# A change to a kernel

A Trainium2 kernel in Tile. Each change is traced through the code before it is run; then its result is given, and at the end why.

## The inputs

From the reference program:

~~~python
kernel_name = 'mk_conv_attn_hybrid_d2_conv_nhwc256_2e4f96'
~~~

The reference program's inputs, by name, type and shape:

~~~text
x: float32 [8, 56, 56, 256]
L0_conv_qkv_w: float32 [768, 256]
L0_conv_qkv_b: float32 [768]
L0_conv_lepe_w: float32 [256, 1, 3, 3]
L0_conv_lepe_b: float32 [256]
L0_conv_out_w: float32 [256, 256]
L0_conv_out_b: float32 [256]
L1_attn_Wq: float32 [256, 256]
L1_attn_bq: float32 [256]
L1_attn_Wk: float32 [256, 256]
L1_attn_bk: float32 [256]
L1_attn_Wv: float32 [256, 256]
L1_attn_bv: float32 [256]
L1_ffn_U_i: float32 [256, 256]
L1_ffn_V_i: float32 [256, 256]
L1_ffn_b_i: float32 [256]
L1_ffn_U_f: float32 [256, 256]
L1_ffn_V_f: float32 [256, 256]
L1_ffn_b_f: float32 [256]
L1_ffn_U_c: float32 [256, 256]
L1_ffn_V_c: float32 [256, 256]
L1_ffn_b_c: float32 [256]
L1_ffn_U_o: float32 [256, 256]
L1_ffn_V_o: float32 [256, 256]
L1_ffn_b_o: float32 [256]
~~~

## The kernel

This version passes the check below.

~~~python
from contextlib import ExitStack
import concourse.bass as bass
import concourse.tile as tile
from concourse import mybir
from concourse._compat import with_exitstack
from concourse.masks import make_identity
F32 = mybir.dt.float32
U32 = mybir.dt.uint32
AF = mybir.ActivationFunctionType
ALU = mybir.AluOpType
AX = mybir.AxisListType
PSUM = bass.MemoryType.PSUM
DRAM = bass.MemoryType.DRAM
SP = mybir.EngineType.SP
P = 128
C = 256
NWIN = 7
R = 8
W = NWIN * R
S = R * R
NREG = NWIN * NWIN
ROW = NWIN * S
N = NREG * S
HD = C // 8
TOPK = 4
KEYS = TOPK * S
ROUNDS = KEYS // 8 // 8
QB = 112
NQB = ROW // QB
NBLK = N // QB
HALO = 3
KB = QB + 2 * HALO
LINES = ROW + 2 * W
LEAD = QB + HALO
TB = 16
PRIORITY = 3000
GATES = 3
J = 4
UJ = C // J
GJ = GATES * UJ
SCALE = 1.0 / 16.0
REPLACED = -3.0e38
MASKED = -1.0e30
def _rsqrt(nc, out, var, eps, mhalf):
    nc.gpsimd.tensor_scalar(out, var, eps, None, ALU.add)
    nc.gpsimd.tensor_tensor(out, out, mhalf, ALU.pow)
def _halve(nc, t, views):
    for v in views:
        for g in (0, 2):
            w = v.rearrange("p (j g u) -> p j g u", g=GATES, u=UJ)[:, :, g, :]
            nc.vector.tensor_scalar(w, w, 0.5, None, ALU.mult)
@with_exitstack
def _layers(ctx: ExitStack, tc, a, out):
    x, xt, xh = a["x"], a["xt"], a["xh"]
    nc = tc.nc
    nb = x.shape[0]
    const = ctx.enter_context(tc.tile_pool(name="const", bufs=1))
    images_p = ctx.enter_context(tc.tile_pool(name="images", bufs=nb))
    rowp = ctx.enter_context(tc.tile_pool(name="row", bufs=2))
    keep = ctx.enter_context(tc.tile_pool(name="keep", bufs=2))
    one = ctx.enter_context(tc.tile_pool(name="one", bufs=1))
    work = ctx.enter_context(tc.tile_pool(name="work", bufs=3))
    two = ctx.enter_context(tc.tile_pool(name="two", bufs=2))
    small = ctx.enter_context(tc.tile_pool(name="small", bufs=6))
    image = ctx.enter_context(tc.tile_pool(name="image", bufs=1))
    rwork = ctx.enter_context(tc.tile_pool(name="r_work", bufs=3))
    dram = ctx.enter_context(tc.tile_pool(name="dram", bufs=1, space=DRAM))
    ps_sc = ctx.enter_context(tc.tile_pool(name="ps_sc", bufs=2, space=PSUM))
    ps_pt = ctx.enter_context(tc.tile_pool(name="ps_pt", bufs=1, space=PSUM))
    ps_av = ctx.enter_context(tc.tile_pool(name="ps_av", bufs=1, space=PSUM))
    ps_mm = ctx.enter_context(tc.tile_pool(name="ps_mm", bufs=2, space=PSUM))
    ps_r = ctx.enter_context(tc.tile_pool(name="ps_r", bufs=1, space=PSUM))
    def bank():
        return ps_mm.tile([P, 512], F32, name="mm")
    ident = const.tile([P, P + 32], F32, name="ident")
    nc.gpsimd.memset(ident, 0.0)
    make_identity(nc, ident[:, :P])
    mhalf = const.tile([P, NQB + 1], F32, name="mhalf")
    nc.vector.memset(mhalf, -0.5)
    grp = const.tile([P, P], F32, name="grp")
    nc.gpsimd.memset(grp, 0.125)
    for mult, base, step in ((1, 0, -8), (-1, 7, 8)):
        nc.gpsimd.affine_select(
            out=grp, in_=grp, compare_op=ALU.is_ge, fill=0.0, base=base,
            pattern=[[step, P // 8], [0, 8]], channel_multiplier=mult,
        )
    mask = const.tile([QB, 3, KB], F32, name="mask")
    nc.gpsimd.memset(mask, 0.0)
    for v in range(3):
        bounds = [(-1, 0, 1), (1, 2 * HALO, -1)]
        if v == 0:
            bounds.append((0, -HALO, 1))
        if v == 2:
            bounds.append((0, KB - HALO - 1, -1))
        for mult, base, step in bounds:
            nc.gpsimd.affine_select(
                out=mask[:, v, :], in_=mask[:, v, :], compare_op=ALU.is_ge, fill=MASKED,
                base=base, pattern=[[step, KB]], channel_multiplier=mult,
            )
    def load(name, shape, src):
        t = const.tile(shape, F32, name=name)
        nc.sync.dma_start(t, src)
        return t
    w0 = load("w0", [P, 2, 3 * C], a["w0t"].rearrange("(k p) o -> p k o", p=P))
    b0 = load("b0", [P, 6], a["b0c"])
    cw = load("cw", [P, 2, 9], a["lepe_w"].rearrange("(k p) t -> p k t", p=P))
    cb = load("cb", [P, 2], a["lepe_b"])
    wo = load("wo", [P, 2, C], a["wot"].rearrange("(k p) o -> p k o", p=P))
    w1 = load("w1", [P, 2, 3 * C], a["w1t"].rearrange("(k p) o -> p k o", p=P))
    b1 = load("b1", [P, 4], a["b1c"])
    wu = load("wu", [P, 2, GATES * C], a["ut"].rearrange("(k p) o -> p k o", p=P))
    bv0 = load("bv0", [QB, C], a["bv0"].to_broadcast((QB, C)))
    bo = load("bo", [QB, C], a["bo"].to_broadcast((QB, C)))
    bv1 = load("bv1", [KB, C], a["bv1"].to_broadcast((KB, C)))
    bu = load("bu", [QB, GATES * C], a["br"].to_broadcast((QB, GATES * C)))
    _halve(nc, wu, [wu[:, k, :] for k in range(2)])
    _halve(nc, bu, [bu])
    diag = const.tile([P, 2, 9, P], F32, name="diag")
    for k in range(2):
        for t in range(9):
            nc.vector.tensor_scalar(diag[:, k, t, :], ident[:, :P], cw[:, k, t : t + 1], None, ALU.mult)
    def norm_and_route(b, im):
        def chunk(p):
            xc = two.tile([P, 2, ROW], F32, name="xchunk")
            nc.sync.dma_start(
                xc, xt[b, :, p * ROW : (p + 1) * ROW].rearrange("(k q) s -> q k s", k=2)
            )
            return xc
        def stats(p):
            if p == 0:
                im["st"] = image.tile([P, 2, NWIN, 6], F32, name="gst")
                im["pool"] = image.tile([P, 2, NREG], F32, name="pool")
            xc = chunk(p)
            for k in range(2):
                nc.vector.bn_stats(im["st"][:, k, p, :], xc[:, k, :])
            nc.vector.tensor_reduce(
                im["pool"][:, :, p * NWIN : (p + 1) * NWIN],
                xc.rearrange("p k (n s) -> p k n s", s=S), AX.X, ALU.add,
            )
        def groups():
            st = im["st"]
            mv = image.tile([P, 2, 2], F32, name="gmv")
            for k in range(2):
                nc.vector.bn_aggr(mv[:, k, :], st[:, k].rearrange("p j s -> p (j s)"))
            im["gm"] = gm = images_p.tile([P, 2, 2], F32, name="gm")
            pm = bank()
            nc.tensor.matmul(pm[:, 0:2], grp, mv[:, :, 0], start=True, stop=True)
            nc.vector.tensor_copy(gm[:, 0, :], pm[:, 0:2])
            d = image.tile([P, 2], F32, name="gd")
            nc.vector.tensor_tensor(d, mv[:, :, 0], gm[:, 0, :], ALU.subtract)
            nc.vector.tensor_tensor(d, d, d, ALU.mult)
            nc.vector.tensor_tensor(d, d, mv[:, :, 1], ALU.add)
            pv = bank()
            nc.tensor.matmul(pv[:, 0:2], grp, d, start=True, stop=True)
            nc.vector.tensor_copy(gm[:, 1, :], pv[:, 0:2])
            im["rs"] = rs = images_p.tile([P, 2], F32, name="grs")
            _rsqrt(nc, rs, gm[:, 1, :], 1e-5, mhalf[:, 0:2])
        def route():
            pool = im["pool"]
            nc.vector.tensor_scalar(pool, pool, 1.0 / S, None, ALU.mult)
            normalize(im, pool)
            qk = image.tile([P, 4, NREG], F32, name="qkr")
            for m in range(4):
                pr = bank()
                for k in range(2):
                    nc.tensor.matmul(
                        pr[:, :NREG], w0[:, k, m * P : (m + 1) * P], pool[:, k, :],
                        start=(k == 0), stop=(k == 1),
                    )
                nc.scalar.activation(
                    qk[:, m, :], pr[:, :NREG], AF.Identity, bias=b0[:, m : m + 1]
                )
            pa = bank()
            for k in range(2):
                nc.tensor.matmul(
                    pa[:NREG, :NREG], qk[:, k, :], qk[:, 2 + k, :],
                    start=(k == 0), stop=(k == 1),
                )
            ar = image.tile([NREG, NREG], F32, name="ar")
            nc.vector.tensor_copy(ar, pa[:NREG, :NREG])
            top = image.tile([NREG, 8], F32, name="atop")
            im["idx"] = idx = images_p.tile([NREG, 8], U32, name="aidx")
            nc.vector.max(top, ar)
            nc.vector.max_index(idx, top, ar)
            im["kd"] = dram.tile([NREG, P, 2 * S], F32, name=f"kd{b}")
            im["vd"] = dram.tile([N, C], F32, name=f"vd{b}")
        def keys_values(p):
            xn = chunk(p)
            normalize(im, xn)
            ks = two.tile([P, NWIN, 2, S], F32, name="ks")
            for m in range(2):
                pk = bank()
                for k in range(2):
                    nc.tensor.matmul(
                        pk[:, :ROW], w0[:, k, C + m * P : C + (m + 1) * P],
                        xn[:, k, :], start=(k == 0), stop=(k == 1),
                    )
                nc.scalar.activation(
                    ks[:, :, m, :], pk[:, :ROW].rearrange("p (q s) -> p q s", s=S),
                    AF.Identity, bias=b0[:, 2 + m : 3 + m],
                )
            nc.sync.dma_start(
                im["kd"][p * NWIN : (p + 1) * NWIN].rearrange("q p s -> p q s"),
                ks.rearrange("p q k s -> p q (k s)"),
            )
            for i in range(NQB):
                pv = bank()
                for k in range(2):
                    nc.tensor.matmul(
                        pv[:QB, :C], xn[:, k, i * QB : (i + 1) * QB], w0[:, k, 2 * C :],
                        start=(k == 0), stop=(k == 1),
                    )
                vs = two.tile([QB, C], F32, name="vs")
                nc.scalar.copy(vs, pv[:QB, :C])
                nc.gpsimd.tensor_tensor(vs, vs, bv0, ALU.add)
                t0 = p * ROW + i * QB
                nc.sync.dma_start(im["vd"][t0 : t0 + QB], vs)
        return (
            [lambda p=p: stats(p) for p in range(NWIN)]
            + [groups, route]
            + [lambda p=p: keys_values(p) for p in range(NWIN)]
        )
    def normalize(im, t):
        for k in range(2):
            nc.vector.tensor_scalar(
                t[:, k, :], t[:, k, :], im["gm"][:, 0, k : k + 1], im["rs"][:, k : k + 1],
                ALU.subtract, ALU.mult,
            )
    def queries_and_lepe(b, p, im, row):
        def queries():
            row["xn"] = xn = one.tile([P, 2, LINES], F32, name="xn")
            nc.sync.dma_start(xn, xh[b, p].rearrange("(k q) s -> q k s", k=2))
            normalize(im, xn)
            row["q"] = q = rowp.tile([P, 2, ROW], F32, name="q")
            for m in range(2):
                pq = bank()
                for k in range(2):
                    nc.tensor.matmul(
                        pq[:, :ROW], w0[:, k, m * P : (m + 1) * P],
                        xn[:, k, :ROW], start=(k == 0), stop=(k == 1),
                    )
                nc.scalar.activation(
                    q[:, m, :], pq[:, :ROW], AF.Identity, bias=b0[:, m : m + 1]
                )
            row["v"] = v = rowp.tile([P, 2, R + 2, W + 2], F32, name="v")
            nc.gpsimd.memset(v[:, :, :, 0:1], 0.0)
            nc.gpsimd.memset(v[:, :, :, W + 1 :], 0.0)
            if p == 0:
                nc.gpsimd.memset(v[:, :, 0, 1 : W + 1], 0.0)
            if p == NWIN - 1:
                nc.gpsimd.memset(v[:, :, R + 1, 1 : W + 1], 0.0)
            row["sum"] = keep.tile([P, 2, R, W], F32, name="sum")
        def values(m):
            xn, v = row["xn"], row["v"]
            wv = w0[:, :, 2 * C + m * P : 2 * C + (m + 1) * P]
            bv = b0[:, 4 + m : 5 + m]
            pv = bank()
            for k in range(2):
                nc.tensor.matmul(
                    pv[:, :ROW], wv[:, k, :], xn[:, k, :ROW],
                    start=(k == 0), stop=(k == 1),
                )
            nc.scalar.activation(
                v[:, m, 1 : R + 1, 1 : W + 1].rearrange("p r (q s) -> p q r s", s=R),
                pv[:, :ROW].rearrange("p (q r s) -> p q r s", r=R, s=R),
                AF.Identity, bias=bv,
            )
            for near, lo, to in ((p - 1, ROW, 0), (p + 1, ROW + W, R + 1)):
                if not 0 <= near < NWIN:
                    continue
                ph = bank()
                for k in range(2):
                    nc.tensor.matmul(
                        ph[:, :W], wv[:, k, :], xn[:, k, lo : lo + W],
                        start=(k == 0), stop=(k == 1),
                    )
                nc.scalar.activation(v[:, m, to, 1 : W + 1], ph[:, :W], AF.Identity, bias=bv)
        def convolve(m):
            pl = bank()
            for t in range(9):
                nc.tensor.matmul(
                    pl[:, :ROW], diag[:, m, t, :],
                    row["v"][:, m, t // 3 : t // 3 + R, t % 3 : t % 3 + W],
                    start=(t == 0), stop=(t == 8),
                )
            nc.scalar.activation(
                row["sum"][:, m].rearrange("p r w -> p (r w)"), pl[:, :ROW], AF.Identity,
                bias=cb[:, m : m + 1],
            )
        return [
            queries,
            lambda: values(0),
            lambda: values(1),
            lambda: convolve(0),
            lambda: convolve(1),
        ]
    def region(n, qi, im, row):
        _, regs = nc.values_load_multi_w_load_instructions(
            im["idx"][n : n + 1, 0:TOPK], engines=[SP], min_val=0, max_val=NREG - 1,
            skip_runtime_bounds_check_because="max_index returns places in 49 columns",
        )
        kg = work.tile([P, TOPK, 2, S], F32, name="kg")
        vg = work.tile([P, 2, C], F32, name="vg")
        for j, reg in enumerate(regs):
            nc.sync.dma_start(
                kg[:, j].rearrange("p k s -> p (k s)"),
                im["kd"][bass.ds(reg, 1)].rearrange("o p s -> p (o s)"),
            )
            nc.sync.dma_start(
                vg[(j % 2) * S : (j % 2 + 1) * S, j // 2, :], im["vd"][bass.ds(reg * S, S), :]
            )
        av = ps_av.tile([P, 2, S], F32, name="av")
        for g in range(4):
            rows = slice(g * HD, (g + 1) * HD)
            sc = ps_sc.tile([P, KEYS], F32, name="sc")
            for k in range(2):
                nc.tensor.matmul(
                    sc[k * S : (k + 1) * S, :], row["q"][rows, k, qi * S : (qi + 1) * S],
                    kg[rows, :, k, :], start=True, stop=True,
                )
            top = small.tile([P, ROUNDS, 8], F32, name="top")
            left = work.tile([P, KEYS], F32, name="left")
            src = sc
            for r in range(ROUNDS):
                nc.vector.max(top[:, r, :], src)
                nc.vector.match_replace(left, top[:, r, :], src, REPLACED)
                src = left
            nmax = small.tile([P, 1], F32, name="nmax")
            nc.gpsimd.tensor_scalar(nmax, top[:, 0, 0:1], -SCALE, None, ALU.mult)
            pe = work.tile([P, KEYS], F32, name="pe")
            nc.scalar.activation(pe, sc, AF.Exp, bias=nmax, scale=SCALE)
            tot = small.tile([P, 1], F32, name="tot")
            nc.vector.scalar_tensor_tensor(
                pe, left, REPLACED, pe, ALU.is_equal, ALU.mult, accum_out=tot
            )
            inv = small.tile([P, 1], F32, name="inv")
            nc.vector.reciprocal(inv, tot)
            nc.scalar.activation(pe, pe, AF.Copy, scale=inv)
            pt = ps_pt.tile([P, 2, P], F32, name="pt")
            for jj in range(2):
                nc.tensor.transpose(pt[:, jj, :], pe[:, jj * P : (jj + 1) * P], ident[:, :P])
            pts = work.tile([P, 2, P], F32, name="pts")
            nc.scalar.copy(pts, pt)
            for k in range(2):
                for jj in range(2):
                    nc.tensor.matmul(
                        av[rows, k, :], vg[:, jj, k * P + g * HD : k * P + (g + 1) * HD],
                        pts[:, jj, k * S : (k + 1) * S], start=(jj == 0), stop=(jj == 1),
                    )
        def add():
            cols = slice(qi * R, (qi + 1) * R)
            nc.vector.tensor_tensor(
                row["sum"][:, :, :, cols], av.rearrange("p k (r s) -> p k r s", s=R),
                row["sum"][:, :, :, cols], ALU.add,
            )
        return add
    def layer_norm(i, src, mv, rs):
        xl = two.tile([QB, C], F32, name="xln")
        nc.vector.tensor_scalar(
            xl, src, mv[:, i, 0:1], rs[:, i : i + 1], ALU.subtract, ALU.mult
        )
        pt = bank()
        for k in range(2):
            nc.tensor.transpose(
                pt[:, k * QB : (k + 1) * QB], xl[:, k * P : (k + 1) * P], ident[:QB, :QB]
            )
        return pt[:, : 2 * QB].rearrange("p (k t) -> p k t", t=QB)
    def project(b, p, im, row):
        def begin():
            row["x1"] = x1 = keep.tile([QB, NQB, C], F32, name="x1")
            row["xc"] = keep.tile([P, 2, LEAD + ROW + HALO], F32, name="xc")
            row["st"] = small.tile([QB, NQB, 6], F32, name="st")
            row["mv"] = small.tile([QB, NQB, 2], F32, name="mv")
            nc.sync.dma_start(
                x1, x[b, p * ROW : (p + 1) * ROW, :].rearrange("(i t) c -> t i c", t=QB)
            )
            for i in range(NQB):
                nc.gpsimd.tensor_tensor(x1[:, i, :], x1[:, i, :], bo, ALU.add)
        def block(i):
            x1, st, mv = row["x1"], row["st"], row["mv"]
            po = bank()
            for k in range(2):
                nc.tensor.matmul(
                    po[:QB, :C],
                    row["sum"][:, k].rearrange("p r w -> p (r w)")[:, i * QB : (i + 1) * QB],
                    wo[:, k, :], start=(k == 0), stop=(k == 1),
                )
            nc.vector.tensor_tensor(x1[:, i, :], po[:QB, :C], x1[:, i, :], ALU.add)
            nc.vector.bn_stats(st[:, i, :], x1[:, i, :])
            nc.vector.bn_aggr(mv[:, i, :], st[:, i, :])
        def end():
            x1, xc, mv = row["x1"], row["xc"], row["mv"]
            rs = small.tile([QB, NQB], F32, name="rs")
            _rsqrt(nc, rs, mv[:, :, 1], 1e-5, mhalf[:QB, :NQB])
            for i in range(NQB):
                nc.scalar.copy(
                    xc[:, :, LEAD + i * QB : LEAD + (i + 1) * QB],
                    layer_norm(i, x1[:, i, :], mv, rs),
                )
            if p == 0:
                nc.gpsimd.memset(xc[:, :, LEAD - HALO : LEAD], 0.0)
            else:
                nc.gpsimd.tensor_copy(xc[:, :, :LEAD], im["xl"])
            if p == NWIN - 1:
                nc.gpsimd.memset(xc[:, :, LEAD + ROW :], 0.0)
            else:
                im["xl"] = images_p.tile([P, 2, LEAD], F32, name="xl")
                nc.gpsimd.tensor_copy(im["xl"], xc[:, :, ROW : ROW + LEAD])
        return [begin] + [lambda i=i: block(i) for i in range(NQB)] + [end]
    def window_attention(b, p, im, row):
        lo = 0 if p else 1
        hi = NQB + 1 if p == NWIN - 1 else NQB
        def queries_keys():
            xc = row["xc"]
            c0, c1 = lo * QB, hi * QB + 2 * HALO
            row["q1"] = q1 = one.tile([P, 2, LEAD + ROW], F32, name="q1")
            row["k1"] = k1 = one.tile([P, 2, LEAD + ROW + HALO], F32, name="k1")
            for off, t, a0, a1 in ((0, q1, c0 + HALO, c1 - HALO), (2, k1, c0, c1)):
                for m in range(2):
                    for f in range(a0, a1, 512):
                        g = min(f + 512, a1)
                        pq = bank()
                        for k in range(2):
                            nc.tensor.matmul(
                                pq[:, : g - f], w1[:, k, (off + m) * P : (off + m + 1) * P],
                                xc[:, k, f:g], start=(k == 0), stop=(k == 1),
                            )
                        nc.scalar.activation(
                            t[:, m, f:g], pq[:, : g - f], AF.Identity,
                            bias=b1[:, off + m : off + m + 1],
                        )
            row["t2"] = one.tile([QB, NQB + 1, C], F32, name="t2")
            row["st2"] = small.tile([QB, NQB + 1, 6], F32, name="st2")
            row["mv2"] = small.tile([QB, NQB + 1, 2], F32, name="mv2")
        def block(i):
            xc, to = row["xc"], row["t2"]
            x1 = row["x1"][:, i - 1, :] if i else im["x1l"]
            n = NQB * p + i - 1
            pv = bank()
            for k in range(2):
                nc.tensor.matmul(
                    pv[:KB, :C], xc[:, k, i * QB : i * QB + KB], w1[:, k, 2 * C :],
                    start=(k == 0), stop=(k == 1),
                )
            v1 = two.tile([KB, C], F32, name="v1")
            nc.scalar.copy(v1, pv[:KB, :C])
            nc.gpsimd.tensor_tensor(v1, v1, bv1, ALU.add)
            ps = bank()
            for k in range(2):
                nc.tensor.matmul(
                    ps[:QB, :KB], row["q1"][:, k, HALO + i * QB : HALO + (i + 1) * QB],
                    row["k1"][:, k, i * QB : i * QB + KB], start=(k == 0), stop=(k == 1),
                )
            s1 = two.tile([QB, KB], F32, name="s1")
            nc.vector.scalar_tensor_tensor(
                s1, ps[:QB, :KB], SCALE, mask[:, 0 if n == 0 else 2 if n == NBLK - 1 else 1, :],
                ALU.mult, ALU.add,
            )
            nmax = small.tile([QB, 1], F32, name="nmax1")
            nc.vector.tensor_reduce(nmax, s1, AX.X, ALU.max, negate=True)
            tot = small.tile([QB, 1], F32, name="tot1")
            nc.scalar.activation(s1, s1, AF.Exp, bias=nmax, accum_out=tot)
            inv = small.tile([QB, 1], F32, name="inv1")
            nc.vector.reciprocal(inv, tot)
            pt = bank()
            nc.tensor.transpose(pt[:KB, :QB], s1, ident[:QB, :QB])
            p1 = two.tile([KB, QB], F32, name="p1")
            nc.scalar.copy(p1, pt[:KB, :QB])
            po = bank()
            nc.tensor.matmul(po[:QB, :C], p1, v1, start=True, stop=True)
            nc.vector.scalar_tensor_tensor(
                to[:, i, :], po[:QB, :C], inv, x1, ALU.mult, ALU.add
            )
            nc.vector.bn_stats(row["st2"][:, i, :], to[:, i, :])
            nc.vector.bn_aggr(row["mv2"][:, i, :], row["st2"][:, i, :])
        def begin_gates():
            row["rs2"] = small.tile([QB, NQB + 1], F32, name="rs2")
            _rsqrt(
                nc, row["rs2"][:, lo:hi], row["mv2"][:, lo:hi, 1], 1e-5, mhalf[:QB, lo:hi]
            )
            for i in range(lo, hi):
                n = NQB * p + i - 1
                nc.sync.dma_start(t2[n][:, b, :], row["t2"][:, i, :])
            if p < NWIN - 1:
                im["x1l"] = images_p.tile([QB, C], F32, name="x1l")
                nc.gpsimd.tensor_copy(im["x1l"], row["x1"][:, NQB - 1, :])
        def gates(i):
            xl = two.tile([P, 2, QB], F32, name="xlT")
            nc.scalar.copy(xl, layer_norm(i, row["t2"][:, i, :], row["mv2"], row["rs2"]))
            gs = two.tile([QB, GATES * C], F32, name="gs")
            for f, g in ((0, 2 * C), (2 * C, 3 * C)):
                pg = bank()
                for k in range(2):
                    nc.tensor.matmul(
                        pg[:QB, : g - f], xl[:, k, :], wu[:, k, f:g],
                        start=(k == 0), stop=(k == 1),
                    )
                nc.scalar.copy(gs[:, f:g], pg[:QB, : g - f])
            nc.gpsimd.tensor_tensor(gs, gs, bu, ALU.add)
            nc.sync.dma_start(xg[NQB * p + i - 1][:, b, :], gs)
        return (
            [queries_keys]
            + [lambda i=i: block(i) for i in range(lo, hi)]
            + [begin_gates]
            + [lambda i=i: gates(i) for i in range(lo, hi)]
        )
    t2 = [dram.tile([QB, nb, C], F32, name=f"t2d{n}") for n in range(NBLK)]
    xg = [dram.tile([QB, nb, GATES * C], F32, name=f"xgd{n}") for n in range(NBLK)]
    V = load("r_v", [P, 2, GATES * C], a["vt"].rearrange("k p m -> p k m"))
    _halve(nc, V, [V[:, k, :] for k in range(2)])
    nc.vector.tensor_scalar(V, V, 0.5, None, ALU.mult)
    state = {
        "h": const.tile([P, 2, 1, nb], F32, name="r_h0"),
        "hc": const.tile([P, 2, nb], F32, name="r_hc0"),
    }
    for t in state.values():
        nc.vector.memset(t, 0.0)
    state["h"] = state["h"][:, :, 0, :]
    def compact(t):
        return t.rearrange("p (c x) -> p c x", x=32)[:, :, :nb]
    def recurrence(blk):
        n, lo = divmod(blk * TB, QB)
        own = {}
        def begin():
            own["gin"] = gin = rwork.tile([P, GATES * C], F32, name="r_gin", bufs=2)
            own["res"] = res = rwork.tile([P, C], F32, name="r_res", bufs=2)
            own["hs"] = rwork.tile([P, 2, TB, nb], F32, name="r_hs", bufs=2)
            nc.sync.dma_start(gin, xg[n][lo : lo + TB].rearrange("t b g -> (t b) g"))
            nc.sync.dma_start(res, t2[n][lo : lo + TB].rearrange("t b g -> (t b) g"))
        def step(t):
            gin, hs, h, hc = own["gin"], own["hs"], state["h"], state["hc"]
            pic = ps_r.tile([P, 2 * UJ], F32, name="r_pic")
            po = ps_r.tile([P, UJ], F32, name="r_po")
            parts = ((pic, 0, 2 * UJ), (po, 2 * UJ, UJ))
            for to, f, w in parts:
                for j in range(J):
                    nc.tensor.matmul(
                        to[32 * j : 32 * j + 32, :], ident[:, nb * t : nb * t + 32],
                        gin[:, j * GJ + f : j * GJ + f + w],
                        start=True, stop=False, skip_group_check=True,
                    )
            for to, f, w in parts:
                for k in range(2):
                    for j in range(J):
                        nc.tensor.matmul(
                            to[32 * j : 32 * j + nb, :], h[:, k, :],
                            V[:, k, j * GJ + f : j * GJ + f + w],
                            start=False, stop=(k == 1), skip_group_check=True,
                        )
            tic = rwork.tile([P, 2 * UJ], F32, name="r_tic")
            nc.vector.transpose(tic, pic)
            ig = rwork.tile([P, 4, nb], F32, name="r_ig")
            nc.scalar.activation(ig, compact(tic), AF.Tanh)
            to_ = rwork.tile([P, UJ], F32, name="r_to")
            nc.vector.transpose(to_, po)
            og = rwork.tile([P, 2, nb], F32, name="r_og")
            nc.scalar.activation(og, compact(to_), AF.Tanh)
            m = rwork.tile([P, 2, nb], F32, name="r_m")
            nc.vector.scalar_tensor_tensor(
                m, ig[:, 0:2, :], 1.0, ig[:, 2:4, :], ALU.add, ALU.mult
            )
            c = rwork.tile([P, 2, nb], F32, name="r_c")
            nc.vector.scalar_tensor_tensor(c, hc, 0.5, m, ALU.mult, ALU.add)
            tch = rwork.tile([P, 2, nb], F32, name="r_tc")
            nc.scalar.activation(tch, c, AF.Tanh, scale=0.5)
            hn = hs[:, :, t, :]
            nc.vector.scalar_tensor_tensor(hn, og, 1.0, tch, ALU.add, ALU.mult)
            state["h"] = hn
            state["hc"] = hc = rwork.tile([P, 2, nb], F32, name="r_hc")
            nc.gpsimd.tensor_tensor(hc, hn, c, ALU.mult)
        def end():
            hs, res = own["hs"], own["res"]
            pt = bank()[:, : 2 * P].rearrange("p (k q) -> p k q", k=2)
            r = res.rearrange("p (j k u) -> p k j u", j=J, k=2)
            for k in range(2):
                nc.tensor.transpose(
                    pt[:, k, :], hs[:, k].rearrange("p t b -> p (t b)"), ident[:, :P]
                )
            for k in range(2):
                nc.vector.scalar_tensor_tensor(
                    r[:, k], pt[:, k, :].rearrange("p (j u) -> p j u", j=J), 0.5, r[:, k],
                    ALU.mult, ALU.add,
                )
            nc.sync.dma_start(
                out[:, blk * TB : (blk + 1) * TB, :].rearrange("b t c -> t b c"), res
            )
        return [begin] + [lambda t=t: step(t) for t in range(TB)] + [end]
    rows = [(b, p) for p in range(NWIN) for b in range(nb)]
    images = [{} for _ in range(nb)]
    state_of = [{} for _ in rows]
    def after(g):
        b, p = rows[g]
        im, row = images[b], state_of[g]
        return project(b, p, im, row) + window_attention(b, p, im, row)
    steps = []
    ready = 0
    def advance(n):
        with tc.high_priority(offset=PRIORITY):
            for s in steps[:n]:
                s()
        del steps[:n]
    norm = norm_and_route(0, images[0])
    for s in norm + queries_and_lepe(0, 0, images[0], state_of[0]):
        s()
    add = None
    for g, (b, p) in enumerate(rows):
        todo = after(g - 1) if g else []
        if p == 0 and b + 1 < nb:
            todo += norm_and_route(b + 1, images[b + 1])
        if g + 1 < len(rows):
            nb_, np_ = rows[g + 1]
            todo += queries_and_lepe(nb_, np_, images[nb_], state_of[g + 1])
        if p and b == 1:
            blocks = (NQB * p - 1) * QB // TB
            for k in range(ready, blocks):
                steps += recurrence(k)
            ready = blocks
            rate = -(-len(steps) // (NWIN * nb))
        for qi in range(NWIN):
            done = region(p * NWIN + qi, qi, images[b], state_of[g])
            if add is not None:
                add()
            add = done
            n = -(-len(todo) // (NWIN - qi))
            for s in todo[:n]:
                s()
            todo = todo[n:]
            if steps:
                advance(rate)
    add()
    for s in after(len(rows) - 1):
        s()
    for k in range(ready, N // TB):
        steps += recurrence(k)
    advance(len(steps))
def _body(tc, a, out):
    _layers(tc, a, out)
def _layout(i):
    import numpy as np
    i = {k: np.asarray(v) for k, v in i.items()}
    x = i["x"]
    b = x.shape[0]
    regions = x.reshape(b, NWIN, R, NWIN, R, C).transpose(0, 5, 1, 3, 2, 4)
    u, v, bg = (
        np.stack([np.atleast_2d(i[f"L1_ffn_{n}_{g}"]) for g in "ico"], 1) for n in "UVb"
    )
    u, v, bg = (
        w.reshape(-1, GATES, J, UJ).transpose(0, 2, 1, 3).reshape(-1, GATES * C)
        for w in (u, v, bg)
    )
    v = v.reshape(J, 2, 32, GATES * C).transpose(1, 0, 2, 3).reshape(2, P, GATES * C)
    cm = x.transpose(0, 3, 1, 2)
    xh = np.zeros((b, NWIN, C, LINES), np.float32)
    xh[..., :ROW] = regions.reshape(b, C, NWIN, ROW).transpose(0, 2, 1, 3)
    for p in range(NWIN):
        if p:
            xh[:, p, :, ROW : ROW + W] = cm[:, :, p * R - 1, :]
        if p < NWIN - 1:
            xh[:, p, :, ROW + W :] = cm[:, :, (p + 1) * R, :]
    a = {
        "xt": regions.reshape(b, C, N),
        "xh": xh,
        "x": x.reshape(b, N, C),
        "w0t": i["L0_conv_qkv_w"].T,
        "b0c": i["L0_conv_qkv_b"].reshape(6, P).T,
        "bv0": i["L0_conv_qkv_b"][None, 2 * C :],
        "lepe_w": i["L0_conv_lepe_w"].reshape(C, 9),
        "lepe_b": i["L0_conv_lepe_b"].reshape(2, P).T,
        "wot": i["L0_conv_out_w"].T,
        "bo": i["L0_conv_out_b"][None],
        "w1t": np.concatenate([i["L1_attn_W" + n].T for n in "qkv"], 1),
        "b1c": np.concatenate([i["L1_attn_bq"], i["L1_attn_bk"]]).reshape(4, P).T,
        "bv1": i["L1_attn_bv"][None],
        "ut": u,
        "vt": v,
        "br": bg,
    }
    return {k: np.ascontiguousarray(v) for k, v in a.items()}
def kernel(**inputs):
    import concourse.bacc as bacc
    from concourse.bass_utils import run_bass_kernel_spmd
    arrays = _layout(inputs)
    nc = bacc.Bacc("TRN2", target_bir_lowering=False, num_devices=1)
    aps = {
        n: nc.dram_tensor(n, v.shape, mybir.dt.from_np(v.dtype), kind="ExternalInput").ap()
        for n, v in arrays.items()
    }
    out = nc.dram_tensor("out", arrays["x"].shape, F32, kind="ExternalOutput").ap()
    with tile.TileContext(nc) as tc:
        _body(tc, aps, out)
    r = run_bass_kernel_spmd(nc, [arrays], core_ids=[0])
    return r.results[0]["out"].reshape(inputs["x"].shape)
~~~

## The check

Each version is built for the chip and then run in the instruction-level simulator with its race detector on. The run must end, and the outputs must be finite and agree with the reference within bounds. A version can fail by a data race, a semaphore race, a deadlock, NaN or inf, wrong values, a read of memory that it has not written, or a refusal by the build. The simulator fills memory that was never written with NaN and refuses most reads of bytes that still belong to an earlier tile. Tile gives a tile its slot at its first write; tiles of one tag take their slots in the order in which the code first writes them, while other ready work may be reordered; a deadlock over slots is found when the kernel is built. The race detector takes semaphore waits and drains, with what follows from them, as order. Queue order serves between TensorE's matmuls and transposes, except in the row-tile case below; on another engine it does not order a compute instruction's write after an earlier compute instruction's read, whatever the distance. It also counts as data races, when nothing orders them, two engines on one PSUM bank and 32-partition quadrant, reads included; two matmuls from different row tiles of one tiling mode into one bank and quadrant; and two Pool instructions in which different Q7 cores both read or both write the same 16 partitions, the cores being counted from each operand's start partition. A wait on an engine's compute instruction covers its earlier compute instructions. Most reads of SBUF or PSUM bytes last written under another tensor's name are refused, padding included.

## Change 1, to the kernel above

~~~diff
--- before.py
+++ after.py
@@ -33,6 +33,8 @@
 LINES = ROW + 2 * W
 LEAD = QB + HALO
 TB = 16
+XB = 8
+SLOTS = 4
 PRIORITY = 3000
 GATES = 3
 J = 4
@@ -72,9 +74,8 @@
     ps_r = ctx.enter_context(tc.tile_pool(name="ps_r", bufs=1, space=PSUM))
     def bank():
         return ps_mm.tile([P, 512], F32, name="mm")
-    ident = const.tile([P, P + 32], F32, name="ident")
-    nc.gpsimd.memset(ident, 0.0)
-    make_identity(nc, ident[:, :P])
+    ident = const.tile([P, P], F32, name="ident")
+    make_identity(nc, ident)
     mhalf = const.tile([P, NQB + 1], F32, name="mhalf")
     nc.vector.memset(mhalf, -0.5)
     grp = const.tile([P, P], F32, name="grp")
@@ -118,7 +119,7 @@
     diag = const.tile([P, 2, 9, P], F32, name="diag")
     for k in range(2):
         for t in range(9):
-            nc.vector.tensor_scalar(diag[:, k, t, :], ident[:, :P], cw[:, k, t : t + 1], None, ALU.mult)
+            nc.vector.tensor_scalar(diag[:, k, t, :], ident, cw[:, k, t : t + 1], None, ALU.mult)
     def norm_and_route(b, im):
         def chunk(p):
             xc = two.tile([P, 2, ROW], F32, name="xchunk")
@@ -338,7 +339,7 @@
             nc.scalar.activation(pe, pe, AF.Copy, scale=inv)
             pt = ps_pt.tile([P, 2, P], F32, name="pt")
             for jj in range(2):
-                nc.tensor.transpose(pt[:, jj, :], pe[:, jj * P : (jj + 1) * P], ident[:, :P])
+                nc.tensor.transpose(pt[:, jj, :], pe[:, jj * P : (jj + 1) * P], ident)
             pts = work.tile([P, 2, P], F32, name="pts")
             nc.scalar.copy(pts, pt)
             for k in range(2):
@@ -497,7 +498,10 @@
                     )
                 nc.scalar.copy(gs[:, f:g], pg[:QB, : g - f])
             nc.gpsimd.tensor_tensor(gs, gs, bu, ALU.add)
-            nc.sync.dma_start(xg[NQB * p + i - 1][:, b, :], gs)
+            nc.sync.dma_start(
+                xg[NQB * p + i - 1][:, b].rearrange("j t g -> t j g"),
+                gs.rearrange("t (j g) -> t j g", g=GJ),
+            )
         return (
             [queries_keys]
             + [lambda i=i: block(i) for i in range(lo, hi)]
@@ -505,7 +509,7 @@
             + [lambda i=i: gates(i) for i in range(lo, hi)]
         )
     t2 = [dram.tile([QB, nb, C], F32, name=f"t2d{n}") for n in range(NBLK)]
-    xg = [dram.tile([QB, nb, GATES * C], F32, name=f"xgd{n}") for n in range(NBLK)]
+    xg = [dram.tile([J, nb, QB, GJ], F32, name=f"xgd{n}") for n in range(NBLK)]
     V = load("r_v", [P, 2, GATES * C], a["vt"].rearrange("k p m -> p k m"))
     _halve(nc, V, [V[:, k, :] for k in range(2)])
     nc.vector.tensor_scalar(V, V, 0.5, None, ALU.mult)
@@ -516,30 +520,42 @@
     for t in state.values():
         nc.vector.memset(t, 0.0)
     state["h"] = state["h"][:, :, 0, :]
+    gins = [const.tile([P, XB, GJ], F32, name=f"r_gin{i}") for i in range(2)]
+    for t in gins:
+        nc.gpsimd.memset(t, 0.0)
+    pics = ps_r.tile([P, SLOTS, 2 * UJ], F32, name="r_pic")
+    pos = ps_r.tile([P, SLOTS, UJ], F32, name="r_po")
+    for t in (pics, pos):
+        t = t.rearrange("p s u -> p (s u)")
+        nc.tensor.matmul(
+            t, gins[0].rearrange("p t g -> p (t g)")[:, :P], wu[:, 0, : t.shape[1]],
+            start=True, stop=True, skip_group_check=True,
+        )
+    def load_terms(t):
+        n, lo = divmod(t, QB)
+        for j in range(J):
+            nc.sync.dma_start(
+                gins[t // XB % 2][32 * j : 32 * j + nb], xg[n][j, :, lo : lo + XB, :]
+            )
+    def place_terms(t, to, f, w):
+        gin, s = gins[t // XB % 2], t % SLOTS
+        nc.scalar.copy(to[:, s : s + 2, :], gin[:, t % XB : t % XB + 2, f : f + w])
     def compact(t):
         return t.rearrange("p (c x) -> p c x", x=32)[:, :, :nb]
     def recurrence(blk):
         n, lo = divmod(blk * TB, QB)
         own = {}
         def begin():
-            own["gin"] = gin = rwork.tile([P, GATES * C], F32, name="r_gin", bufs=2)
             own["res"] = res = rwork.tile([P, C], F32, name="r_res", bufs=2)
             own["hs"] = rwork.tile([P, 2, TB, nb], F32, name="r_hs", bufs=2)
-            nc.sync.dma_start(gin, xg[n][lo : lo + TB].rearrange("t b g -> (t b) g"))
             nc.sync.dma_start(res, t2[n][lo : lo + TB].rearrange("t b g -> (t b) g"))
         def step(t):
-            gin, hs, h, hc = own["gin"], own["hs"], state["h"], state["hc"]
-            pic = ps_r.tile([P, 2 * UJ], F32, name="r_pic")
-            po = ps_r.tile([P, UJ], F32, name="r_po")
-            parts = ((pic, 0, 2 * UJ), (po, 2 * UJ, UJ))
-            for to, f, w in parts:
-                for j in range(J):
-                    nc.tensor.matmul(
-                        to[32 * j : 32 * j + 32, :], ident[:, nb * t : nb * t + 32],
-                        gin[:, j * GJ + f : j * GJ + f + w],
-                        start=True, stop=False, skip_group_check=True,
-                    )
-            for to, f, w in parts:
+            hs, h, hc = own["hs"], state["h"], state["hc"]
+            at = blk * TB + t
+            if at % XB == 0 and at + XB < N:
+                load_terms(at + XB)
+            pic, po = pics[:, at % SLOTS, :], pos[:, at % SLOTS, :]
+            for to, f, w in ((pic, 0, 2 * UJ), (po, 2 * UJ, UJ)):
                 for k in range(2):
                     for j in range(J):
                         nc.tensor.matmul(
@@ -547,6 +563,9 @@
                             V[:, k, j * GJ + f : j * GJ + f + w],
                             start=False, stop=(k == 1), skip_group_check=True,
                         )
+            ahead = at % 2 == 0 and at + 2 < N
+            if ahead:
+                place_terms(at + 2, pics, 0, 2 * UJ)
             tic = rwork.tile([P, 2 * UJ], F32, name="r_tic")
             nc.vector.transpose(tic, pic)
             ig = rwork.tile([P, 4, nb], F32, name="r_ig")
@@ -563,6 +582,8 @@
             nc.vector.scalar_tensor_tensor(c, hc, 0.5, m, ALU.mult, ALU.add)
             tch = rwork.tile([P, 2, nb], F32, name="r_tc")
             nc.scalar.activation(tch, c, AF.Tanh, scale=0.5)
+            if ahead:
+                place_terms(at + 2, pos, 2 * UJ, UJ)
             hn = hs[:, :, t, :]
             nc.vector.scalar_tensor_tensor(hn, og, 1.0, tch, ALU.add, ALU.mult)
             state["h"] = hn
@@ -574,7 +595,7 @@
             r = res.rearrange("p (j k u) -> p k j u", j=J, k=2)
             for k in range(2):
                 nc.tensor.transpose(
-                    pt[:, k, :], hs[:, k].rearrange("p t b -> p (t b)"), ident[:, :P]
+                    pt[:, k, :], hs[:, k].rearrange("p t b -> p (t b)"), ident
                 )
             for k in range(2):
                 nc.vector.scalar_tensor_tensor(
@@ -612,6 +633,10 @@
             todo += queries_and_lepe(nb_, np_, images[nb_], state_of[g + 1])
         if p and b == 1:
             blocks = (NQB * p - 1) * QB // TB
+            if not ready:
+                load_terms(0)
+                place_terms(0, pics, 0, 2 * UJ)
+                place_terms(0, pos, 2 * UJ, UJ)
             for k in range(ready, blocks):
                 steps += recurrence(k)
             ready = blocks
~~~

### Trace

1. Hunks in order.
   - Constants `XB = 8`, `SLOTS = 4`.
   - `ident` shrinks to [128,128] and its memset goes; `diag` and the transposes use all of `ident`.
   - `gates` writes `xg[n]` in layout [J, nb, QB, GJ]; the DRAM tile takes that shape.
   - Two `const` tiles `r_gin0`, `r_gin1` [128, 8, 192] replace the `rwork` tag `r_gin`.
   - `pics` [128,4,128] and `pos` [128,4,64] are allocated once in `ps_r` and seeded by one matmul each.
   - `load_terms` and `place_terms` are new; `step` drops the identity matmuls and calls these two.
   - The main loop primes them at the first `p and b == 1`.

2. Shapes. `hs[:, k].rearrange("p t b -> p (t b)")` is transposed into the 128 partitions of `pt[:, k, :]`, so TB*nb = 128 and nb = 8. NQB = 4, QB = 112, N = 3136. The old slice `nb * t : nb * t + 32` was the only user of identity columns 128..159. The remaining uses are `ident[:QB, :QB]` and the full 128. Nothing else reads the removed columns.

3. SBUF space. Added: 2 x 8 x 192 x 4 = 12288 bytes. Removed: 2 x 3072 for `r_gin` and 128 for `ident`. Pool totals after the change, in bytes per partition: const 57088, images 16384, row 16448, keep 24448, one 18656, work 21504, two 30272, small 4224, image 1888, r_work 7744. The sum is 198656, against about 212992 usable. It fits with 14 KiB over.

4. PSUM space. `pics` takes 4*128*4 = 2048 bytes, exactly one bank; `pos` takes 1024, padded to one bank. sc 2, pt 1, av 1, mm 2 and these 2 make 8 banks.

5. Do the matmuls with `start=False` add onto data that ScalarE wrote? The Trainium skill's page on PSUM says that ScalarE and VectorE writes leave the written-bits alone, and a matmul without the first flag adds where the bit is set. The seeding matmul has `start=True`, output [128,512] for `pics` and [128,256] for `pos`, with lhsT [128,128]. It clears the bank and then sets the bits of every used column in all four quadrants. No later `start=True` goes to either bank, since both tiles are held and every recurrence matmul says `start=False`. So the add works. The seed itself is 0 * `wu`, finite zeros.

6. Are all PSUM rows read by `nc.vector.transpose(tic, pic)` written? Rows 32j+8..32j+31 come from `place_terms`, which copies all 128 partitions of `gin`. Those partitions were memset to zero and DMAs touch only `32 * j : 32 * j + nb`. They are finite.

7. Slot rotation. At even `at`, `place_terms(at + 2, ...)` writes slots (at+2)%4 and the next. at=0 fills slots 2,3 while steps 0,1 use 0,1; at=2 fills 0,1 after steps 0,1 were traced. At at=3134 `ahead` is false. Each step's terms are placed once per use. The slice `t % XB : t % XB + 2` reaches at most 6:8. Engines sharing one bank are accesses to one tile, which are ordered by bank. No conflict shows.

8. `gins` rotation. At at=8 `load_terms(16)` fills buffer 0. Its last reader was `place_terms(6)`, traced at step 4; `place_terms(8)` at step 6 read buffer 1. The next reader of buffer 0 is step 14. The tile dependencies cover both directions. `lo : lo + XB` stays inside a block, since 112 = 14*8.

9. Layout of the new DMA. `gs.rearrange("t (j g) -> t j g", g=GJ)` is [112,4,192], and the destination `[:, b].rearrange("j t g -> t j g")` is the same shape. The load gives [8,8,192] on both sides. Legal, with contiguous last dims.

10. The moved read: `load_terms(at + XB)` reaches 8 time steps past the current step, possibly into the next `xg` tile. Who has written that tile in code order? The queue limit is `blocks = (NQB * p - 1) * QB // TB`. For p=1 it is 3*112/16 = 21 blocks, steps 0..335, which use exactly `xg[0..2]`. The old code read only inside those blocks. Now at=328 calls `load_terms(336)`, and divmod(336,112) = (3,0), so it reads `xg[3][j, :, 0:8, :]` for all eight images.

11. When is that traced? Each block gives 18 steps, so 378 are queued at row (p=1,b=1), and rate = ceil(378/56) = 7. Block 20 starts at index 360; its `begin` is 360, so t=8 is index 369. Call number 369//7 = 52, which runs indices 364..370. Calls 0..6 belong to row (1,1), 42..48 to (1,7), and 49..53 to (2,0). Call 52 is row (2,0), qi=3.

12. When is image 7 of `xg[3]` written? n=3 is p=1, i=0, in `after` of row (1,7), which is `todo` in row (2,0). The list holds `project` 6 entries (0..5), `queries_keys` 6, `block` 0..3 at 7..10, `begin_gates` 11, `gates(0)` 12 up to 15, then 5 query steps: 21 in all. Each qi takes 3. qi=3 takes 9,10,11, and `gates(0)` comes at qi=4. The advance at qi=3 therefore traces the load before image 7's write to `xg[3]`.

13. Could scheduling mend this? No. The dependency is recorded in traced order: the load precedes the write, so the later write waits for the load. Images 0..6 are written, but `xg[3][j, 7, 0:8, :]` holds bytes that nothing has yet written. The load at at=320 asks for 328..335, n=2, lo=104, which is written, so at=328 is the first bad one.

14. The priming load. `load_terms(0)` at row (1,1) reads `xg[0]`, whose image 7 was written during row (1,0). That one is in order.

15. Weighing. Bits, slots, space and bank sharing hold. The prefetch across the `blocks` boundary reads one image of `xg[3]` before its write, on every schedule. The values there are the NaN fill, which would pass through `gins` into `pics` at `place_terms(336)`, so NaN is the second form the same fault could take. The forecast is a read of never-written DRAM.

Verdict before the run: it reads memory that it has not written, or goes out of bounds (chance of passing: 4 in 100).

### Result

The version produced NaN or inf.

~~~text
NonfiniteError: xgd3_219 has 1536 nan elements, 12.5%
~~~

## Trying a fix

Steps 10 to 13 found this: `xgd3_219` is `xg[3]`, and the 1536 NaN elements are image 7's 8 × 192, 12.5% of one load's 12288. The limit `blocks` must leave `XB` written steps past the queued ones; trimming it there covers every window and `place_terms` too.

~~~diff
--- before.py
+++ after.py
@@ -633,5 +633,5 @@
             todo += queries_and_lepe(nb_, np_, images[nb_], state_of[g + 1])
         if p and b == 1:
-            blocks = (NQB * p - 1) * QB // TB
+            blocks = ((NQB * p - 1) * QB - XB) // TB
             if not ready:
                 load_terms(0)
~~~

For p=1 the limit becomes 20 blocks; step 312 loads 320..327 from `xg[2]`, and step 328 is queued only once `xg[3]` to `xg[6]` are written for all images. Later windows end at 48, 76, 104, 132 and 160 blocks, leaving 36 for the tail. No tile or slot is added. The remaining risk is a fault in the accumulation onto ScalarE's terms or in bank ordering that the early stop hid, though slots and written-bits recount correctly. Chance of passing: 85 in 100.

The patched version passed the check.

The passing run shows that no unwritten read is left in any window and that no later fault was hidden behind the one reported; the patched version was not run on a chip. By the printed counts only the window at p=1 had such a read. Each later window queued 28 blocks, 504 steps at rate 9, so for p=2 to 5 its boundary load was traced at qi=6 of the next row with b=0, after `gates(0)`, and for p=6 in the tail. The patch cures the fault and keeps the prefetch whole. Rounding by `TB` withholds 16 steps per window, though the load needs only `XB`, so each window's last block is queued with the next window's, or in the tail. Deferring only the boundary's `load_terms` inside `step` would have little room: it must come after image 7's write and still before `place_terms(336)`, which step 334 of the same block calls.

## Why change 1 failed

The deciding rule comes from the code's tracing order: Tile orders a read only after the writes traced before it, and a write traced later waits for that read. Before the change, `begin` loaded only its own block's terms, so the bound `blocks` on queued blocks also bounded every read.

On a chip (not run), the load would take old DRAM bytes for image 7 and nothing reloads them. The recurrence would use wrong gate terms.

The trace in hindsight. The cause was reached, but not the reported form: step 15 calls NaN "the second form" and forecasts "a read of never-written DRAM". The message names the DRAM tile's own bytes, so the NaN fill was reported there and not later in `pics`.

Steps 10 to 12 decided it, and their counts hold when redone. Step 3's total also recounts. The result settles the claim of steps 13 and 15 that only one image was missing. The patched version keeps `pics`, `pos`, the seeding matmul and both prefetches, which supports steps 5 to 8 in the simulator only.

To carry over. When a change adds a prefetch to steps queued under a readiness bound, check the last queued step that fetches: compute the indices it fetches, and find whether every producer of those bytes, each image included, is traced before it.
